# A change to a kernel

A Trainium2 kernel in raw Bass. Each change is traced through the code before it is run; then its result is given, and at the end why.

## The inputs

From the reference program:

~~~python
kernel_name = 'mk_early_fusion_d1_tok_img256_r4_36b31c'
~~~

The reference program's inputs, by name, type and shape:

~~~text
x: float32 [64, 64, 64, 64]
txt: float32 [64, 128, 64]
L0_tok_ln_q_w: float32 [64]
L0_tok_ln_q_b: float32 [64]
L0_tok_Wq: float32 [64, 64]
L0_tok_ln_kv_w: float32 [64]
L0_tok_ln_kv_b: float32 [64]
L0_tok_Wkv: float32 [128, 64]
L0_tok_proj_w: float32 [64, 64]
L0_tok_proj_b: float32 [64]
L0_attn_gamma: float32 [64]
L0_attn_beta: float32 [64]
L0_attn_Wq: float32 [64, 256]
L0_attn_Wk: float32 [64, 256]
L0_attn_Wv: float32 [64, 256]
L0_attn_Wg: float32 [64, 256]
L0_attn_bg: float32 [256]
L0_attn_Wo: float32 [256, 64]
L0_attn_bo: float32 [64]
L0_ffn_route_id: int32 [64]
L0_ffn_Wi: float32 [128, 64]
L0_ffn_bi: float32 [128]
L0_ffn_Wr: float32 [2, 16, 128, 128]
L0_ffn_br: float32 [2, 16, 128]
L0_ffn_Ws: float32 [2, 1, 128, 128]
L0_ffn_bs: float32 [2, 1, 128]
L0_ffn_Wo: float32 [64, 128]
L0_ffn_bo: float32 [64]
~~~

## The kernel

This version passes the check below. Parts that the changes do not touch are left out, as marked.

~~~python
from contextlib import ExitStack
import numpy as np
import concourse.bass as bass
from concourse import mybir
ALU = mybir.AluOpType
ACT = mybir.ActivationFunctionType
AX = mybir.AxisListType.X
F32 = mybir.dt.float32
F16 = mybir.dt.float16
I32 = mybir.dt.int32
NEWTON = 3
ROOT_FACTOR = 0.375
PAIRS, RING = 32, 4
P = 128
# ... lines 15 to 19 left out
def spread(ap, axis, count):
    ap = ap.unsqueeze(axis)
    shape = list(ap.shape)
    shape[axis] = count
    return ap.to_broadcast(shape)
# ... lines 25 to 31 left out
class Memory:
    def __init__(self, nc, stack, prefix=""):
        self.nc, self.stack, self.prefix = nc, stack, prefix
    def sb(self, name, shape, dtype=F32):
        return self.stack.enter_context(self.nc.sbuf_tensor(self.prefix + name, shape, dtype))
    def ps(self, name, shape, dtype=F32):
        return self.stack.enter_context(self.nc.psum_tensor(self.prefix + name, shape, dtype))
    def sem(self, name):
        return self.stack.enter_context(self.nc.semaphore(self.prefix + name))
# ... lines 41 to 43 left out
class SetupWeights:
    LOADS, SPLITS, OTHERS = 11, 8, 5
    FIRST, ALL = 13, 21
    def __init__(self, x, w, k, t, scratch, banks):
        C = 64
        self.x, self.w, self.k, self.bank = x, w, k, banks
# ... lines 50 to 66 left out
        self.vec, self.product, self.weights_moved = t.sem("vec"), t.sem("product"), t.sem("weights_moved")
# ... lines 68 to 94 left out
    def constants(self, pool):
# ... lines 96 to 103 left out
        pool.tensor_copy(self.k.ident16[:], self.k.ident[:]).then_inc(self.made, 1)
    def stepper(self, dve):
        def step(instruction):
            self.steps += 1
            instruction.then_inc(self.vec, 1)
            dve.wait_ge(self.vec, self.steps)
# ... lines 110 to 128 left out
    def prepare_split(self, dve):
# ... lines 130 to 132 left out
        split = [(self.k.w_qk[:, 0].rearrange("p (g a h c) -> p a g h c", g=4, a=2, h=2)[:, n],
# ... lines 134 to 142 left out
    def halves(self, dve, n, dst, src_of, scale=1.0):
        dve.wait_ge(self.product, n + 1)
        dve.tensor_scalar(dst[0:64, 0:64], src_of(0), scale, None, ALU.mult)
        dve.tensor_scalar(dst[64:128, 64:128], src_of(1), scale, None, ALU.mult).then_inc(self.weights_moved, 1)
# ... lines 147 to 154 left out
    def move_part(self, dve, n):
        step = self.stepper(dve)
        def copy(dst, src, scale=1.0):
            dve.wait_ge(self.product, n + 1)
            dve.tensor_scalar(dst, src, scale, None, ALU.mult).then_inc(self.weights_moved, 1)
        bank = self.bank[n % 2]
# ... lines 161 to 183 left out
    def turn_first(self, pe):
        pe.wait_ge(self.made, 2)
        pe.wait_ge(self.vec, self.FIRST)
        pe.transpose(self.next_bank(pe)[:, 0:128], self.wkv2[:].rearrange("p a b -> p (a b)"), self.k.ident[:]).then_inc(self.product, 1)
        pe.transpose(self.next_bank(pe)[:, 0:64], self.wq2[:].rearrange("p a b -> p (a b)"),
                     self.k.ident[0:64, 0:64]).then_inc(self.product, 1)
    def turn_part(self, pe, n):
        bank = self.next_bank(pe)
# ... lines 192 to 202 left out
        else:
            pe.wait_ge(self.vec, self.ALL)
            last = pe.transpose(bank[:, 0:32], self.brs[:], self.k.ident[0:32, 0:32])
        last.then_inc(self.product, 1)
def local_attention(nc, x, w, text_store, zT, k):
    ROOTING = 10
    with ExitStack() as stack:
# ... lines 210 to 224 left out
        top = t.sb("top", [P, 16])
        weight = t.sb("weight", [P, 256])
        inv = [t.sb(f"inv{i}", [P, 16]) for i in range(2)]
# ... lines 228 to 235 left out
        logit, var, half_sq, denom = l_bank[:, 0:256], l_bank[:, 256:324], l_bank[:, 324:392], l_bank[:, 392:408]
# ... lines 237 to 249 left out
        top_ready, shifted, exp_ready = t.sem("top_ready"), t.sem("shifted"), t.sem("exp_ready")
        weight_ready, denom_ready, inv_ready = t.sem("weight_ready"), t.sem("denom_ready"), t.sem("inv_ready")
        v_mm, wv_done, agg_part, agg_ready = t.sem("v_mm"), t.sem("wv_done"), t.sem("agg_part"), t.sem("agg_ready")
# ... lines 253 to 289 left out
        with nc.Block() as block:
# ... lines 291 to 320 left out
            def _(pool):
# ... lines 322 to 343 left out
                def normalise(u, half):
# ... lines 345 to 347 left out
                    pool.tensor_tensor(agg_n[:].rearrange("p (g d) -> p g d", d=8),
                                       agg[:].rearrange("p (g d) -> p g d", d=8),
                                       spread(inv[half][:], 2, 8), ALU.mult).then_inc(agg_n_ready, 1)
                def weigh_text(r):
# ... lines 352 to 354 left out
                    pool.tensor_tensor(part, part, spread(k.gamma_row[:], 1, 2), ALU.mult).then_inc(text_weighted, 1)
                    pool.wait_ge(text_weighted, r + 1)
                    pool.tensor_tensor(part, part, spread(k.beta_row[:], 1, 2), ALU.add).then_inc(text_done, 1)
                def second_text_part(m):
                    pool.wait_ge(text_hi, m + 1)
                    pool.tensor_tensor(text_split[m][:, :, 1, :], k.h_tok[:, 16 * m:16 * m + 16, 2, :], text_split[m][:, :, 0, :],
                                       ALU.subtract).then_inc(text_split_ready, 1)
# ... lines 362 to 380 left out
            def _(act):
                load_half(act, x, k, 0, 0, 0)
                load_half(act, x, k, 0, 0, 1)
                def reorder(r, slot, half, i):
                    s2 = slot % 2
                    act.wait_ge(x_loaded[s2][half], 16 * (r // 2) + 16)
                    if i == 0:
                        wait(act, v_mm, 8 * (r - RING) + 4 * half + 4)
# ... lines 389 to 393 left out
                def square_pixels(r, slot, half, img, part):
# ... lines 395 to 397 left out
                    bank = square_banks(r, half, part)[img]
# ... lines 399 to 410 left out
                def affine_means(r):
# ... lines 412 to 414 left out
                    act.activation(q_hatT[:], q_bank[:, 0:256], ACT.Identity, bias=k.lnq_b[:, 0:1],
                                   scale=k.lnq_w[:, 0:1]).then_inc(q_hatT_ready, 1)
                def move_queries(r, slot):
                    wait(act, kq_done, 8 * (r - 2) + 8)
                    act.wait_ge(q_mm, r + 1)
                    act.activation(q[slot % 2][:].rearrange("p a b -> p (a b)"), q_bank[:, 256:512], ACT.Copy).then_inc(q_ready, 1)
                def exponential(u):
                    act.wait_ge(shifted, u + 1)
                    act.activation(logit, logit, ACT.Exp).then_inc(exp_ready, 1)
                def turned(u):
                    act.wait_ge(agg_turned, u + 1)
                    wait(act, proj_mm, u)
                    act.activation(aggT[:], token_bank(u)[:, 0:P], ACT.Copy).then_inc(aggT_ready, 1)
                def first_text_part(m):
                    act.wait_ge(text_done, 8 * m + 8)
                    act.wait_ge(feat_done, 2 * PAIRS)
                    act.wait_ge(v_mm, 4 * (2 * PAIRS - 4))
                    act.activation(text_split[m][:, :, 0, :], k.h_tok[:, 16 * m:16 * m + 16, 2, :], ACT.Copy).then_inc(text_hi, 1)
                def move_text(m, a):
                    act.wait_ge(text_turned, 2 * m + a + 1)
                    act.wait_ge(v_mm, 4 * (2 * PAIRS - 6))
                    act.wait_ge(feat_done, 2 * PAIRS)
                    act.activation(zT[:, 16 * m + 8 * a:16 * m + 8 * a + 8, 2 * P:3 * P], text_bank, ACT.Copy).then_inc(text_moved, 1)
                def normalise_text(b):
                    act.wait_ge(text_ready, 1)
                    act.activation(k.h_tok[:, b, 2, :], k.h_tok[:, b, 2, :], ACT.Identity, bias=text_shift[:, b:b + 1],
                                   scale=text_rstd[:, b:b + 1]).then_inc(text_normed, 1)
# ... lines 442 to 510 left out
            def _(pe):
                last = [None, None]
                def tile_pair(banks, slot, half, n, weights):
                    for img in range(2):
                        block = slice(64 * img, 64 * img + 64)
                        for side in range(2):
                            last[img] = pe.matmul(banks[img][64 * side:64 * side + 64, n % 8], patch_tile(slot, half, n, img, side),
# ... lines 518 to 533 left out
                def prepare_b(r):
                    pe.wait_ge(q_hat_ready, r + 1)
                    for half in range(2):
                        last = pe.transpose(q_bank[:, P * half:P * half + P], q_hat[:, P * half:P * half + P], k.ident[:])
# ... lines 538 to 550 left out
                def values(u, slot, half, i):
                    if u < LATE or 4 * (u - LATE) + i < 3:
                        wait(pe, wv_done, min(4 * u + i, 4 * LATE))
                        if u >= LATE and i > 0:
                            pe.wait_ge(summed_squares[i - 1], 4 * PAIRS)
                    else:
                        pe.wait_ge(wv_done, 4 * u + i - 2)
                    bank = value_bank(u, i)
                    for j in range(4):
                        last = pe.matmul(bank[:, j, :], patches(slot, half, i, j), k.w_v[:],
                                         start=True, stop=True)
                    last.then_inc(v_mm, 1)
# ... lines 563 to 569 left out
                def turn(u):
# ... lines 571 to 573 left out
                    pe.transpose(token_bank(u)[:, 0:P], agg_n[:], k.ident[:]).then_inc(agg_turned, 1)
                def project(u, slot, half):
                    pe.wait_ge(aggT_ready, u + 1)
                    bank = token_bank(u)
                    pe.matmul(bank[:, P:2 * P], aggT[:], k.w_proj[:], start=True, stop=False)
                    pe.matmul(bank[:, P:2 * P], feat_ch[slot][:, half, :], k.mean_ident[:], start=False, stop=True).then_inc(proj_mm, 1)
                def sum_last(half, i):
                    pe.wait_ge(wv_done, 4 * LAST + i + 1)
                    pe.wait_ge(kq_done, 4 * LAST + 4)
                    for n in range(4 * i, 4 * i + 4):
                        last = pe.matmul(last_sum, k.ident[:], wv[half][:, n], start=(n == 0), stop=(n == 15))
                    if i == 3:
                        last.then_inc(last_summed, 1)
                def body(r, slot, halves=(0, 1)):
                    for half in halves:
# ... lines 589 to 596 left out
                        if unit_in(u - 1):
                            values(u - 1, prev, other, 0)
# ... lines 599 to 602 left out
                        if unit_in(u - 1):
                            values(u - 1, prev, other, 1)
                        if unit_in(u):
                            keys(u, slot, half, 3)
                        if unit_in(u - 1):
                            values(u - 1, prev, other, 2)
# ... lines 609 to 618 left out
                        if unit_in(u - 1):
                            values(u - 1, prev, other, 3)
# ... lines 621 to 628 left out
                def empty(slot):
                    values(LAST, at(slot, -1), 1, 0)
                    turn_text(2, 0)
                    values(LAST, at(slot, -1), 1, 1)
                    values(LAST, at(slot, -1), 1, 2)
                    turn_text(2, 1)
                    values(LAST, at(slot, -1), 1, 3)
# ... lines 636 to 645 left out
                pe.wait_ge(setup.vec, 3)
# ... lines 647 to 674 left out
            def _(dve):
# ... lines 676 to 706 left out
                def normalise_means(r, slot):
                    view = "p (g c) -> p g c"
                    dve.wait_ge(rstd_ready, r + 1)
                    dve.scalar_tensor_tensor(out=q_hat[:].rearrange(view, g=4), in0=q_bank[:, 256:512].rearrange(view, g=4),
                                             scalar=ROOT_FACTOR / 16, in1=spread(rstd[slot % 2][:, 32:34].rearrange("p g m -> p (g m)"), 2, 64),
                                             op0=ALU.mult, op1=ALU.mult).then_inc(q_hat_ready, 1)
                def score(u, r, slot, half, i):
                    dve.wait_ge(k_mm, 4 * u + i + 1)
                    dve.wait_ge(q_ready, r + 1)
                    dve.tensor_tensor(kq[:, 4 * i:4 * i + 4, :], k_bank[i % 2][:],
                                      spread(q[slot % 2][:, half, :], 1, 4), ALU.mult).then_inc(kq_done, 1)
                def sum_scores(u, part):
# ... lines 719 to 721 left out
                    dve.tensor_reduce(logit[:, P * part:P * part + P],
                                      kq[:, 8 * part:8 * part + 8].rearrange("p n (h d) -> p (n h) d", d=8), AX, ALU.add).then_inc(logits_raw, 1)
                def scale_logits(u, slot, half):
                    dve.wait_ge(logits_raw, 2 * u + 2)
                    rs = rstd[slot % 2][:, 16 * half:16 * half + 16].rearrange("p g m -> p (g m)")
                    dve.tensor_tensor(logit.rearrange("p (a h) -> p a h", h=8), logit.rearrange("p (a h) -> p a h", h=8),
                                      spread(rs, 2, 8), ALU.mult).then_inc(logits_ready, 1)
                def find_top(u):
                    dve.wait_ge(logits_ready, u + 1)
                    dve.tensor_reduce(top[:], logit.rearrange("p (n g) -> p g n", g=16), AX, ALU.max).then_inc(top_ready, 1)
                def shift(u):
                    dve.wait_ge(top_ready, u + 1)
                    dve.tensor_tensor(logit.rearrange("p (n g) -> p n g", g=16), logit.rearrange("p (n g) -> p n g", g=16),
                                      spread(top[:], 1, 16), ALU.subtract).then_inc(shifted, 1)
                def weights(u, slot, half):
                    dve.wait_ge(exp_ready, u + 1)
                    wait(dve, wv_done, 4 * u)
                    rs = rstd[slot % 2][:, 16 * half:16 * half + 16].rearrange("p g m -> p (g m)")
                    dve.tensor_tensor(weight[:].rearrange("p (a h) -> p a h", h=8), logit.rearrange("p (a h) -> p a h", h=8),
                                      spread(rs, 2, 8), ALU.mult).then_inc(weight_ready, 1)
                def denominators(u):
                    dve.wait_ge(exp_ready, u + 1)
                    dve.tensor_reduce(denom, logit.rearrange("p (n g) -> p g n", g=16), AX, ALU.add).then_inc(denom_ready, 1)
                def invert(u, half):
                    dve.wait_ge(denom_ready, u + 1)
                    wait(dve, agg_n_ready, u - 1)
                    dve.reciprocal(inv[half][:], denom).then_inc(inv_ready, 1)
                def weigh(u, half, i):
                    dve.wait_ge(v_mm, 4 * u + i + 1)
                    dve.wait_ge(weight_ready, u + 1)
                    wait(dve, agg_ready, u - 1)
                    dve.tensor_tensor(wv[half][:, 4 * i:4 * i + 4, :].rearrange("p n (h d) -> p (n h) d", d=8),
                                      value_bank(u, i)[:].rearrange("p n (h d) -> p (n h) d", d=8),
                                      spread(weight[:, 64 * i:64 * i + 64], 2, 8), ALU.mult).then_inc(wv_done, 1)
# ... lines 756 to 788 left out
                def divide_last(half):
# ... lines 790 to 792 left out
                    dve.tensor_tensor(agg_n[:].rearrange("p (g d) -> p g d", d=8), last_sum.rearrange("p (g d) -> p g d", d=8),
                                      spread(inv[half][:], 2, 8), ALU.mult).then_inc(agg_n_ready, 1)
                def body(r, slot, halves=(0, 1)):
                    for half in halves:
# ... lines 797 to 807 left out
                        if now:
                            score(u, r, slot, half, 0)
# ... lines 810 to 818 left out
                        if now:
                            score(u, r, slot, half, 1)
# ... lines 821 to 826 left out
                        if now:
                            score(u, r, slot, half, 2)
# ... lines 829 to 848 left out
                        if now:
                            score(u, r, slot, half, 3)
# ... lines 851 to 865 left out
                score(0, 0, 0, 0, 0)
                for r in range(18, 25):
                    measure_text(r)
                score(0, 0, 0, 0, 1)
                for r in range(25, PAIRS):
                    measure_text(r)
                score(0, 0, 0, 0, 2)
                sum_scores(0, 0)
                score(0, 0, 0, 0, 3)
                text_roots()
                body(0, 0, (1,))
                over_pairs(body, 1)
def tied_scores(nc, zT, h_half, h_stores, h_source, k):
    GROUPS, CHUNKS, TEXT = 16, 12, 4
# ... lines 880 to 894 stand in the diff
        projected, moved_a, moved_v, summed = t.sem("projected"), t.sem("moved_a"), t.sem("moved_v"), t.sem("summed")
        vec, exp_ready, att_turned, att_used = t.sem("vec"), t.sem("exp_ready"), t.sem("att_turned"), t.sem("att_used")
        h_loaded = t.sem("h_loaded")
        PARTS = (2, 0, 1)
        UNITS = [(g, j) for j in PARTS for g in range(4)]
        TURNS = {2: (4, 5), 3: (6, 7), 5: (8,), 6: (9, 10), 7: (11,)}
        def by_vector(u):
# ... lines 902 to 907 left out
        def place(m):
            return PARTS[m // 4], GROUPS * (m % 4)
        def per_token(tile, m):
            j, b = place(m)
            return tile[:].rearrange("p (j b) -> p j b", j=2)[:, j, b:b + GROUPS].unsqueeze(2).to_broadcast([P, GROUPS, 64])
        def move(eng, u, a, done, op):
            eng.wait_ge(projected, 16 * u + a + 1)
            wait(eng, summed, u - 1)
            for kind in range(2):
                last = op(qk[u % 2][:, kind, :, :, 4 * a:4 * a + 4],
                          bank[a % 4][:, :, kind].rearrange("p s h c -> p c h s"))
            last.then_inc(done, 1)
        with nc.Block() as block:
            @block.sync
            def _(sp):
# ... lines 923 to 925 left out
                sp.wait_ge(centred, CHUNKS - TEXT)
# ... lines 927 to 929 left out
            def _(pool):
                for n in range(CHUNKS - TEXT):
                    z = normed[(n + TEXT) % 3]
                    pool.wait_ge(scaled, n + 1)
                    pool.tensor_tensor(z[:], z[:], spread(k.gamma_row[:], 1, GROUPS), ALU.mult).then_inc(weighted, 1)
                    pool.wait_ge(weighted, n + 1)
                    pool.tensor_tensor(z[:], z[:], spread(k.beta_row[:], 1, GROUPS), ALU.add).then_inc(norm_ready, 1)
            @block.tensor
            def _(pe):
                def turn(m):
                    pe.wait_ge(split_ready, m - TEXT + 1)
                    for a in range(2):
                        wait(pe, z_moved, 2 * (m - TEXT - 1) + a + 1)
                        for i in range(8):
                            last = pe.transpose(turn_bank[a][:, i, :], split[m % 2][:, 8 * a + i].rearrange("p s c -> p (s c)"), k.ident16[:])
                        last.then_inc(turned, 1)
                def project(u, part_of):
                    g, j = UNITS[u]
                    for s in range(16 * part_of, 16 * part_of + 16):
                        a = s // 4
                        if s % 16 == 0:
                            wait(pe, z_moved, 2 * (4 * PARTS.index(j) + part_of - TEXT) + 2)
# ... lines 952 to 954 left out
                        for part in range(2):
                            last = pe.matmul(bank[a % 4][:, s % 4].rearrange("p k h c -> p (k h c)"),
                                             zT[:, s, P * j:P * j + P], k.w_qk[:, part, P * g:P * g + P],
# ... lines 958 to 960 left out
                def score_sums(u, first, count):
# ... lines 962 to 965 left out
                    for c in range(first, first + count):
                        for h in range(2):
                            last = pe.matmul(s_bank[64 * h:64 * h + 64, g], q[:, 0, c, h], q[:, 1, c, h],
# ... lines 969 to 971 left out
                pe.matmul(s_bank[:].rearrange("p g t -> p (g t)"), k.ident[0:1, :], k.ident[0:1, 1:2].to_broadcast([1, 256]),
# ... lines 973 to 975 left out
                for u in range(1, len(UNITS)):
                    for n in range(4):
                        project(u, n)
                    score_sums(u - 1, 0, 8)
                    for m in TURNS.get(u, ())[:1]:
                        turn(m)
                    score_sums(u - 1, 8, 16)
                    for m in TURNS.get(u, ())[1:]:
# ... lines 984 to 992 stand in the diff
                    wait(act, norm_ready, m - TEXT + 1)
                    wait(act, turned, 2 * (m - TEXT - 1))
                    act.activation(split[m % 2][:, :, 0, :], normed[m % 3][:], ACT.Copy).then_inc(hi_ready, 1)
                def move_turned(m):
                    j, b = place(m)
                    for a in range(2):
                        act.wait_ge(turned, 2 * (m - TEXT) + a + 1)
                        act.activation(zT[:, b + 8 * a:b + 8 * a + 8, P * j:P * j + P], turn_bank[a][:], ACT.Copy).then_inc(z_moved, 1)
                def moves(u, columns):
                    for a in columns:
                        move(act, u, a, moved_a, lambda o, i: act.activation(o, i, ACT.Copy, scale=1.0 / 64))
# ... lines 1004 to 1022 left out
                move_turned(8)
                moves(6, (0, 1, 2))
                first_part(10)
                moves(6, by_scalar(6)[3:])
                move_turned(9)
                first_part(11)
                move_turned(10)
                moves(7, by_scalar(7))
# ... lines 1031 to 1038 stand in the diff
                def step(instruction):
                    instruction.then_inc(rooting, 1)
                    count[0] += 1
                    dve.wait_ge(rooting, count[0])
                def centre(m):
                    j, b = place(m)
                    if m >= TEXT + 3:
                        dve.wait_ge(split_ready, m - TEXT - 2)
                    dve.tensor_tensor(normed[m % 3][:], k.h_tok[:, b:b + GROUPS, j, :], per_token(mean, m), ALU.subtract).then_inc(centred, 1)
                def scale(m):
                    z = normed[m % 3]
                    dve.wait_ge(centred, m - TEXT + 1)
                    dve.tensor_tensor(z[:], z[:], per_token(rstd, m), ALU.mult).then_inc(scaled, 1)
                def second_part(m):
                    dve.wait_ge(hi_ready, m - TEXT + 1)
                    dve.tensor_tensor(split[m % 2][:, :, 1, :], normed[m % 3][:], split[m % 2][:, :, 0, :],
                                      ALU.subtract).then_inc(split_ready, 1)
# ... lines 1056 to 1080 left out
                scale(4)
# ... lines 1082 to 1084 left out
                scale(5)
                centre(6)
                scale(6)
# ... lines 1088 to 1094 left out
                scale(7)
# ... lines 1096 to 1103 left out
                scale(8)
# ... lines 1105 to 1107 left out
                scale(9)
# ... lines 1109 to 1115 left out
                scale(10)
# ... lines 1117 to 1119 left out
                scale(11)
                moves(6, (11,))
                second_part(10)
                moves(6, (15,))
                moves(7, (3,))
                second_part(11)
                moves(7, (7, 11, 15))
# ... lines 1127 to 1160 stand in the diff
        rstd = [t.sb(f"ffn_rstd{i}", [P, 2 * CH]) for i in range(2)]
        normed = [t.sb(f"ffn_normed{i}", [P, CH, 64]) for i in range(4)]
        split = [t.sb(f"ffn_split{i}", [P, CH, 2, 64], F16) for i in range(4)]
        v_bank = t.ps("value_bank", [P, 2, 256])
        g_bank = t.ps("gate_bank", [P, 64, CH])
# ... lines 1166 to 1173 stand in the diff
        hi_ready, split_ready, z_turned, z_moved = t.sem("hi_ready"), t.sem("split_ready"), t.sem("z_turned"), t.sem("z_moved")
        h_stored, joined, bias_joined = t.sem("h_stored"), t.sem("joined"), t.sem("bias_joined")
        late_centred, late_split, late_moved = t.sem("late_centred"), t.sem("late_split"), t.sem("late_moved")
        expert_turned, expert_moved = t.sem("expert_turned"), t.sem("expert_moved")
        late_r_bank = g_bank[:].rearrange("p t l -> p (t l)").rearrange("p (l c) -> p l c", c=64)
        late_z_bank = dict(zip(range(19, CHUNKS), [b[:].rearrange("p a b -> p (a b)").bitcast(F16).rearrange("p (l t) -> p l t", t=P)
                                                   for b in (o_bank[2], o_bank[3], v_bank, o_bank[0], o_bank[1])]))
        expert_bank = z_bank[:].rearrange("p l t -> p (l t)").bitcast(F32).rearrange("p (e c) -> p e c", e=4)
        def over_chunks(body):
            for n in range(CHUNKS):
                body(n, n % 2)
        def room(m):
            return m % 2 if m < CHUNKS - 4 else (m + 2) % 4
        def inside(n):
            return 0 <= n < CHUNKS
        z_tokens = zT[:].rearrange("p b l -> p (b l)").rearrange("p (t l) -> p t l", l=192)
        zcols = zT[:].rearrange("p b l -> p (b l)").rearrange("p (t l) -> p l t", l=192)
        z_rows = zT[:].rearrange("p b l -> p (b l)").rearrange("p (t l) -> p t l", l=192)
        with nc.Block() as block:
            @block.sync
            def _(sp):
                sp.dma_start(k.w_exp[:, :, 0:P], experts).then_inc(k.experts_loaded, 16)
                for n in range(0, CHUNKS, 4):
                    sp.wait_ge(added, n + 4)
                    sp.dma_start(h_store[:, n * CH:n * CH + 4 * CH, :], h_half[:, n * CH:n * CH + 4 * CH, :]).then_inc(h_stored, 16)
                sp.wait_ge(h_stored, 16 * (CHUNKS // 4))
            @block.gpsimd
            def _(pool):
                def bias_part(n):
                    part = h_half[:, 64 * n:64 * n + 64, :]
                    pool.tensor_tensor(part, part, spread(k.attn_bo_row[:], 1, 64), ALU.add).then_inc(biased, 1)
                bias_part(0)
                for n in range(2):
                    pool.tensor_tensor(k.w_shared[:, n, :], k.w_shared[:, n, :], k.ident[:], ALU.add).then_inc(joined, 1)
                pool.wait_ge(joined, 2)
                pool.wait_ge(k.experts_loaded, 16)
                for n in range(2):
                    part = k.w_exp[:, 16 * n:16 * n + 16, 0:P]
                    pool.tensor_tensor(part, part, spread(k.w_shared[:, n, :], 1, 16), ALU.add).then_inc(joined, 1)
# ... lines 1213 to 1215 left out
                def second_part(m):
                    pool.wait_ge(hi_ready, m + 1)
                    part = split[room(m)]
                    pool.tensor_tensor(part[:, :, 1, :], normed[room(m)][:], part[:, :, 0, :], ALU.subtract).then_inc(split_ready, 1)
                def centre(m):
                    pool.wait_ge(measured, 4 * m + 4)
                    mean = k.stats[:, 4 * m:4 * m + 4, :, 1].rearrange("p g m -> p (g m)")
                    pool.tensor_tensor(normed[room(m)][:], h_half[:, m * CH:m * CH + CH, :], spread(mean, 2, 64),
                                       ALU.subtract).then_inc(late_centred, 1)
# ... lines 1225 to 1234 left out
            def _(pe):
                def project_values(n, a):
                    wait(pe, v_ready, 4 * n + a)
                    for i in range(2):
                        for part in range(2):
                            last = pe.matmul(v_bank[:, i], zcols[:, n * CH + 2 * a + i, :], k.w_vg[:, part, 0:256],
                                             start=(part == 0), stop=(part == 1))
                    last.then_inc(v_mm, 1)
                def project_gates(n, q):
                    half, side = q // 2, q % 2
                    wait(pe, gate_ready, 4 * n + q)
                    for part in range(2):
                        last = pe.matmul(g_bank[:], k.w_vg[:, part, 256 + P * half:256 + P * half + P],
                                         z_tokens[:, 64 * side:64 * side + 64, n * CH:n * CH + CH],
                                         start=(part == 0), stop=(part == 1))
                    last.then_inc(g_mm, 1)
                def mix(n, par, unit):
                    half, first = unit // 2, unit % 2 * (CH // 2)
                    pe.wait_ge(v_ready, 4 * n + 4)
                    wait(pe, gated_ready, UNITS * (n - 1) + unit + 1)
                    for i in range(CH // 2):
                        for h in range(4):
                            head = 4 * half + h
                            last = pe.matmul(o_bank[unit][32 * h:32 * h + 32, i], v[par][:, first + i, 32 * head:32 * head + 32],
                                             k.att_blocks[:, head], start=True, stop=True)
                    last.then_inc(mixed, 1)
                def output(n, par):
                    pe.wait_ge(gated_ready, UNITS * n + UNITS)
                    bank = r_bank
                    if n == CHUNKS - 1:
                        pe.wait_ge(gate_ready, 4 * CHUNKS)
                        bank = late_r_bank
                    else:
                        wait(pe, added, n)
                    for i in range(CH):
                        for half in range(2):
                            for side in (slice(0, 64), slice(64, 128)):
                                last = pe.matmul(bank[side, i], gatedT[par][:, half, i, side], k.attn_wo[:, half],
                                                 start=(half == 0), stop=(half == 1))
                    last.then_inc(out_mm, 1)
                def turn_experts(a):
                    pe.wait_ge(joined, 3 + a // 4)
                    wait(pe, expert_moved, a)
                    for i in range(4):
                        last = pe.transpose(expert_bank[:, i], k.w_exp[:, 4 * a + i, 0:P], k.ident[:])
                    last.then_inc(expert_turned, 1)
                def turn_normed(m, par):
                    pe.wait_ge(split_ready, m + 1)
                    if m == 0:
                        pe.wait_ge(expert_moved, 8)
                    wait(pe, z_moved, m)
                    for i in range(CH):
                        last = pe.transpose(z_bank[:, i, :], split[par][:, i].rearrange("p s c -> p (s c)"), k.ident16[:])
                    last.then_inc(z_turned, 1)
                def turn_late(m):
                    for i in range(CH):
                        last = pe.transpose(late_z_bank[m][:, i, :], split[room(m)][:, i].rearrange("p s c -> p (s c)"), k.ident16[:])
# ... lines 1292 to 1299 stand in the diff
                        if a == 2 and inside(n - 2):
                            output(n - 2, par)
                        if a == 3 and inside(n - 6):
                            turn_normed(n - 6, par)
                        if a < 3 and 3 <= n and 3 * (n - 3) + a < 8:
                            turn_experts(3 * (n - 3) + a)
                over_chunks(body)
                for unit in range(UNITS):
# ... lines 1308 to 1322 left out
            def _(act):
                def values(n, par, a):
                    act.wait_ge(v_mm, 4 * n + a + 1)
                    wait(act, mixed, 4 * (n - 2) + 4)
                    act.activation(v[par][:, 2 * a:2 * a + 2], v_bank[:], ACT.Copy, scale=1.0 / 64).then_inc(v_ready, 1)
                def open_gates(n, par, q):
                    half, side = q // 2, q % 2
                    act.wait_ge(g_mm, 4 * n + q + 1)
                    wait(act, gated_ready, UNITS * (n - 2) + UNITS)
                    act.activation(gate[par][:, half, 64 * side:64 * side + 64], g_bank[:], ACT.Sigmoid, bias=k.bg_col[:, half:half + 1],
                                   scale=1.0 / 64).then_inc(gate_ready, 1)
                def move_experts(a):
                    act.wait_ge(expert_turned, a + 1)
                    act.activation(k.w_exp[:, 4 * a:4 * a + 4, 0:P], expert_bank, ACT.Copy).then_inc(expert_moved, 1)
                def first_part(m):
                    act.wait_ge(norm_ready, m + 1)
                    if m not in (20, 21):
                        wait(act, z_turned, m - 1 if m < 20 else m - 3)
                    act.activation(split[room(m)][:, :, 0, :], normed[room(m)][:], ACT.Copy).then_inc(hi_ready, 1)
                def move_normed(m):
                    act.wait_ge(z_turned, m + 1)
                    act.activation(z_rows[:, :, m * CH:m * CH + CH], z_bank[:].rearrange("p l t -> p t l"), ACT.Copy).then_inc(z_moved, 1)
                def move_late(m):
                    act.wait_ge(z_turned, m + 1)
# ... lines 1347 to 1354 stand in the diff
                            move_normed(n - 7)
                        if a == 3 and inside(n - 5):
                            first_part(n - 5)
                over_chunks(body)
                move_normed(17)
                first_part(19)
                move_normed(18)
                move_late(19)
                for m in range(20, CHUNKS):
# ... lines 1364 to 1368 left out
            def _(dve):
# ... lines 1370 to 1374 left out
                def multiply(n, par, unit):
                    half, first = unit // 2, unit % 2 * (CH // 2)
                    dve.wait_ge(gate_ready, 4 * n + 2 * half + 2)
                    wait(dve, out_mm, n - 1)
                    dve.wait_ge(mixed, UNITS * n + unit + 1)
                    dve.tensor_tensor(gatedT[par][:, half, first:first + CH // 2], o_bank[unit][:],
                                      gate[par][:, half].rearrange("p t i -> p i t")[:, first:first + CH // 2], ALU.mult).then_inc(gated_ready, 1)
                def add(n):
                    dve.wait_ge(out_mm, n + 1)
                    dve.wait_ge(biased, n // 8 + 1)
                    bank = r_bank[:] if n < CHUNKS - 1 else late_r_bank
                    dve.tensor_tensor(h_half[:, n * CH:n * CH + CH, :], h_half[:, n * CH:n * CH + CH, :], bank, ALU.add).then_inc(added, 1)
                def measure(n, i):
                    dve.wait_ge(added, n + 1)
                    group = n * (CH // 2) + i
                    dve.bn_stats(k.stats[:, group:group + 1].rearrange("p g m s -> p (g m s)"),
                                 h_half[:, n * CH + 2 * i:n * CH + 2 * i + 2, :].rearrange("p m c -> p c m")).then_inc(measured, 1)
                def roots(g, part):
                    if part == 0:
                        dve.wait_ge(measured, 8 * g + 8)
                        step(dve.tensor_scalar(var[:], k.stats[:, CH * g:CH * g + CH, :, 2].rearrange("p g m -> p (g m)"), 1.0 / 64, EPS,
# ... lines 1396 to 1401 left out
                def centre(m):
# ... lines 1403 to 1405 left out
                    dve.tensor_tensor(normed[room(m)][:], h_half[:, m * CH:m * CH + CH, :], spread(mean, 2, 64), ALU.subtract).then_inc(centred, 1)
                def scale(m):
                    dve.wait_ge(centred, m + 1)
                    dve.wait_ge(rstd_ready, m // 2 + 1)
                    dve.tensor_tensor(normed[room(m)][:], normed[room(m)][:], spread(rstd[m // 2 % 2][:, m % 2 * CH:m % 2 * CH + CH], 2, 64),
                                      ALU.mult).then_inc(norm_ready, 1)
                def late_scale(m):
# ... lines 1413 to 1417 left out
                    part = normed[room(m)]
                    dve.tensor_tensor(part[:], part[:], spread(rstd4[:, CH * (m - 20):CH * (m - 20) + CH], 2, 64), ALU.mult).then_inc(norm_ready, 1)
                def late_second_part(m):
                    dve.wait_ge(hi_ready, m + 1)
                    part = split[room(m)]
                    dve.tensor_tensor(part[:, :, 1, :], normed[room(m)][:], part[:, :, 0, :], ALU.subtract).then_inc(late_split, 1)
                def body(n, par):
                    for a in range(4):
                        if inside(n - 4) and n % 2 == 0:
                            roots((n - 4) // 2, a)
                        if inside(n - 1):
                            multiply(n - 1, 1 - par, a)
                        if a == 1 and inside(n - 5):
                            centre(n - 5)
                        if a == 2 and inside(n - 5):
                            scale(n - 5)
# ... lines 1434 to 1441 left out
                scale(19)
# ... lines 1443 to 1446 left out
                dve.wait_ge(measured, 4 * CHUNKS)
# ... lines 1448 to 1453 left out
                for m in range(20, CHUNKS):
# ... lines 1455 to 1458 left out
                dve.tensor_copy(z_rows[:, :, 22 * CH:22 * CH + CH], late_z_bank[22].rearrange("p l t -> p t l")).then_inc(late_moved, 1)
def feed_forward(nc, zT, h_dram, out, k):
    B, L, RING = 64, 384, 4
    with ExitStack() as stack:
# ... lines 1463 to 1467 left out
        bank = [[t.ps(f"ff_bank{n}_{i}", [P, 512]) for i in range(2)] for n in range(4)]
# ... lines 1469 to 1486 left out
        with nc.Block() as block:
# ... lines 1488 to 1513 left out
            def _(pe):
                def layer(n, b, slot):
                    par = slot % 2
                    dst = bank[n][par]
                    wait(pe, relu[n], b - 1)
                    if n == 0:
                        tokens = zT.rearrange("p (b a) l -> p b a l", a=2)[:, bass.ds(b, 1)]
# ... lines 1521 to 1523 left out
                    else:
                        pe.wait_ge(relu[n - 1], b + 1)
                        pe.wait_ge(selected, b + 1)
                        last = pe.matmul(dst[:, 0:L], w_sel[slot][:, n - 1, 0:P], hid[n - 1][par][:], start=True, stop=True)
                    last.then_inc(mm[n], 1)
                def last_layer(b, slot):
                    pe.wait_ge(relu[2], b + 2)
                    wait(pe, final_ready, b - 2)
                    for row in range(2):
                        for j in range(3):
                            for side in range(2):
                                last = pe.matmul(bank[3][slot // 2][64 * side:64 * side + 64, 192 * row + 64 * j:192 * row + 64 * j + 64],
                                                 hid[2][slot + row][:, P * j + 64 * side:P * j + 64 * side + 64], k.ffn_wo[:],
# ... lines 1537 to 1546 left out
            def _(act):
                def relu_of(n, b, slot):
                    par = slot % 2
                    act.wait_ge(mm[n], b + 1)
                    wait(act, mm[n + 1], b - 1 if n == 0 else b - 3)
                    bias = k.bi[:, 0:1] if n == 0 else w_sel[slot][:, n - 1, P:P + 1]
                    act.activation(hid[n][par if n == 0 else slot][:], bank[n][par][:, 0:L], ACT.Relu, bias=bias,
                                   scale=1.0 / 64 if n == 0 else 1.0).then_inc(relu[n], 1)
# ... lines 1555 to 1560 left out
            def _(dve):
                def hidden(b, slot):
                    par = slot % 2
                    dve.wait_ge(mm[1], b + 1)
                    wait(dve, mm[2], b - 1)
                    dve.tensor_scalar(hid[1][par][:], bank[1][par][:, 0:L], w_sel[slot][:, 0, P:P + 1], 0.0,
                                      ALU.add, ALU.max).then_inc(relu[1], 1)
                def finish(b, slot):
                    pair = slot // 2
                    dve.wait_ge(res_ready[pair], count(16, b, slot))
                    dve.tensor_tensor(res[pair][:], res[pair][:], spread(k.ffn_bo_row[:], 1, 6), ALU.add).then_inc(res_biased, 2)
# ... lines 1572 to 1575 left out
                    dve.tensor_tensor(final[pair][:], bank[3][pair][:, 0:384].rearrange("p (j c) -> p j c", j=6),
# ... lines 1577 to 1583 left out
class Kept:
    def __init__(self, m):
        sb = m.sb
        self.ident, self.ident16, self.parity = sb("ident", [P, P]), sb("ident16", [P, P], F16), sb("parity", [P, 2])
# ... lines 1588 to 1593 left out
        self.bg_col, self.attn_wo = sb("bg_col", [P, 2]), sb("attn_wo", [P, 2, 64])
        self.w_qk, self.w_vg = sb("w_qk", [P, 2, 512], F16), sb("w_vg", [P, 2, 512], F16)
        self.wi_hi, self.wi_lo, self.ffn_wo = sb("wi_hi", [P, P], F16), sb("wi_lo", [P, P], F16), sb("ffn_wo", [P, 64])
# ... lines 1597 to 1600 left out
def early_fusion(nc, x, w, out):
    B, L, C = 64, 384, 64
# ... lines 1603 to 1605 left out
    with ExitStack() as outer:
# ... lines 1607 to 1609 left out
        k.h_tok = tokens_buffer[:].rearrange("p (b j c) -> p b j c", j=3, c=C)
        h_half = tokens_buffer[:].rearrange("p (l c) -> p l c", c=C)
        zT = m.sb("zT", [P, B, L], F16)
        room = zT[:].rearrange("p b l -> p (b l)").bitcast(F32)
        with ExitStack() as early:
            t = Memory(nc, early)
            k.x_half = [[room[:, 2048 * (2 * i + n):2048 * (2 * i + n) + 2048] for n in range(2)] for i in range(2)]
            k.first_pixels = room[:, 8192:12288].rearrange("p (i a h w b) -> p i a h w b", i=4, a=2, h=2, b=2)
# ... lines 1618 to 1623 stand in the diff
        tied_output(nc, zT, h_half, h2_dram.rearrange(halves, a=2), w["ffn_Wr"].rearrange("l e o i -> o (l e) i"), k)
        z2 = zT[:].rearrange("p b l -> p (b l)").rearrange("p (t l) -> p t l", t=P)
        feed_forward(nc, z2, h2_dram, out, k)
_OUT = (64, 384, 64)
def kernel(**inputs):
    from concourse import bacc
    from concourse.bass_utils import run_bass_kernel_spmd
# ... lines 1631 to 1641 left out
~~~

## The check

Each version is built for the chip and then run in the instruction-level simulator with its race detector on. The run must end, and the outputs must be finite and agree with the reference within bounds. A version can fail by a data race, a semaphore race, a deadlock, NaN or inf, wrong values, a read of memory that it has not written, or a refusal by the build. The simulator fills memory that was never written with NaN and refuses most reads of bytes that still belong to an earlier tile.

## Change 1, to the kernel above

~~~diff
--- before.py
+++ after.py
@@ -880,15 +880,19 @@
     with ExitStack() as stack:
         t = Memory(nc, stack)
         var, root, half_sq, rstd, mean = (t.sb(n, [P, 128]) for n in ("attn_var", "attn_root", "attn_half_sq", "attn_rstd", "attn_mean"))
-        normed = [t.sb(f"attn_normed{i}", [P, GROUPS, 64]) for i in range(3)]
-        split = [t.sb(f"attn_split{i}", [P, GROUPS, 2, 64], F16) for i in range(2)]
+        normed = [k.first_room[:, 1024 * i:1024 * i + 1024].rearrange("p (b c) -> p b c", c=64) for i in range(3)]
+        split = [k.first_room[:, 3072:4096].bitcast(F16).rearrange("p (b s c) -> p b s c", s=2, c=64),
+                 t.sb("attn_split1", [P, GROUPS, 2, 64], F16)]
         qk = [t.sb(f"qk{i}", [P, 2, 32, 2, 64]) for i in range(2)]
         score, top, denom, inv = t.sb("score", [P, 4, 64]), t.sb("stop", [P, 4]), t.sb("sdenom", [P, 4]), t.sb("sinv", [P, 4])
         att2 = t.sb("att2", [P, 4, 64, 2])
         bank = [t.ps(f"qk_bank{i}", [P, 4, 2, 2, 32]) for i in range(4)]
         s_bank = t.ps("score_bank", [P, 4, 64])
         turn_bank = [t.ps(f"attn_turn{i}", [P, 8, P], F16) for i in range(2)]
-        t_bank = [b[:].rearrange("p s k h c -> p (s k h c)") for b in bank]
+        att_bank = t.ps("att_bank", [P, 4, P])
+        first_values = [b[:].rearrange("p s k h c -> p (s k h c)").rearrange("p (i c) -> p i c", i=2) for b in bank]
+        first_gates = [b[:].rearrange("p i t -> p (i t)").bitcast(F32).rearrange("p (t l) -> p t l", l=8) for b in turn_bank]
+        z_tokens = zT[:].rearrange("p b l -> p (b l)").rearrange("p (t l) -> p t l", l=192)
         stored, rooting = t.sem("stored"), t.sem("rooting")
         centred, scaled, weighted, norm_ready = t.sem("centred"), t.sem("scaled"), t.sem("weighted"), t.sem("norm_ready")
         hi_ready, split_ready, turned, z_moved = t.sem("hi_ready"), t.sem("split_ready"), t.sem("turned"), t.sem("z_moved")
@@ -984,9 +988,21 @@
                         turn(m)
                     score_sums(u - 1, 24, 8)
                 score_sums(len(UNITS) - 1, 0, 32)
-                pe.wait_ge(vec, 6)
+                pe.wait_ge(z_moved, 2 * (CHUNKS - TEXT))
+                for a in range(4):
+                    for i in range(2):
+                        for part in range(2):
+                            last = pe.matmul(first_values[a][:, i], z_tokens[:, :, 2 * a + i], k.w_vg[:, part, 0:256],
+                                             start=(part == 0), stop=(part == 1))
+                    last.then_inc(k.v_mm, 1)
+                for side in range(2):
+                    for part in range(2):
+                        last = pe.matmul(first_gates[side], k.w_vg[:, part, 256:256 + P], z_tokens[:, 64 * side:64 * side + 64, 0:8],
+                                         start=(part == 0), stop=(part == 1))
+                    last.then_inc(k.g_mm, 1)
+                pe.wait_ge(vec, 5)
                 for g in range(4):
-                    pe.transpose(t_bank[g][:, 0:P], att2[:, g].rearrange("p t a -> p (t a)"), k.ident[:]).then_inc(att_turned, 1)
+                    pe.transpose(att_bank[:, g], att2[:, g].rearrange("p t a -> p (t a)"), k.ident[:]).then_inc(att_turned, 1)
             @block.scalar
             def _(act):
                 def first_part(m):
@@ -1031,8 +1047,19 @@
                 move_turned(11)
                 for u in range(8, len(UNITS)):
                     moves(u, by_scalar(u))
-                act.wait_ge(vec, 3)
-                act.activation(score[:], score[:], ACT.Exp).then_inc(exp_ready, 1)
+                def first_value(a):
+                    act.wait_ge(k.v_mm, a + 1)
+                    act.activation(k.first_v[:, 2 * a:2 * a + 2], first_values[a], ACT.Copy, scale=1.0 / 64).then_inc(k.v_ready, 1)
+                first_value(0)
+                first_value(1)
+                act.wait_ge(vec, 2)
+                act.activation(score[:], score[:], ACT.Exp, scale=32 ** -0.5 * 384 ** -0.5).then_inc(exp_ready, 1)
+                first_value(2)
+                first_value(3)
+                for side in range(2):
+                    act.wait_ge(k.g_mm, side + 1)
+                    act.activation(k.first_gate[:, 0, 64 * side:64 * side + 64], first_gates[side], ACT.Sigmoid, bias=k.bg_col[:, 0:1],
+                                   scale=1.0 / 64).then_inc(k.gate_ready, 1)
             @block.vector
             def _(dve):
                 count = [0]
@@ -1127,34 +1154,29 @@
                 for u in range(8, len(UNITS)):
                     moves(u, by_vector(u))
                 dve.wait_ge(summed, len(UNITS))
-                scale_of = 32 ** -0.5 * 384 ** -0.5
-                dve.tensor_scalar(score[:], s_bank[:], scale_of, None, ALU.mult).then_inc(vec, 1)
+                dve.tensor_reduce(top[:], s_bank[:], AX, ALU.max).then_inc(vec, 1)
                 dve.wait_ge(vec, 1)
-                dve.tensor_reduce(top[:], score[:], AX, ALU.max).then_inc(vec, 1)
-                dve.wait_ge(vec, 2)
-                dve.tensor_tensor(score[:], score[:], spread(top[:], 2, 64), ALU.subtract).then_inc(vec, 1)
+                dve.tensor_tensor(score[:], s_bank[:], spread(top[:], 2, 64), ALU.subtract).then_inc(vec, 1)
                 dve.wait_ge(exp_ready, 1)
                 dve.tensor_reduce(denom[:], score[:], AX, ALU.add).then_inc(vec, 1)
+                dve.wait_ge(vec, 3)
+                dve.reciprocal(inv[:], denom[:]).then_inc(vec, 1)
                 dve.wait_ge(vec, 4)
-                dve.reciprocal(inv[:], denom[:]).then_inc(vec, 1)
-                dve.wait_ge(vec, 5)
                 for a in range(2):
                     last = dve.tensor_tensor(att2[:, :, :, a], score[:], spread(inv[:], 2, 64), ALU.mult)
                 last.then_inc(vec, 1)
-                for g in range(4):
-                    dve.wait_ge(att_turned, g + 1)
-                    for h in range(2):
-                        last = dve.tensor_tensor(k.att_blocks[:, 2 * g + h].rearrange("p (s a) -> p s a", a=2),
-                                                 spread(t_bank[g][:, 64 * h:64 * h + 64], 2, 2),
-                                                 spread(k.parity[:], 1, 64), ALU.mult)
-                    last.then_inc(att_used, 1)
+                dve.wait_ge(att_turned, 4)
+                for half in range(2):
+                    dve.tensor_tensor(k.att_blocks[:, 4 * half:4 * half + 4].rearrange("p g (s a) -> p (g s) a", a=2),
+                                      spread(att_bank[:, 2 * half:2 * half + 2].rearrange("p g t -> p (g t)"), 2, 2),
+                                      spread(k.parity[:], 1, 256), ALU.mult).then_inc(att_used, 1)
 def tied_output(nc, zT, h_half, h_store, experts, k):
     CH, CHUNKS = 8, 24
     UNITS = 4
     with ExitStack() as stack:
         t = Memory(nc, stack)
-        v = [t.sb(f"v{i}", [P, CH, 256]) for i in range(2)]
-        gate = [t.sb(f"gate{i}", [P, 2, P, CH]) for i in range(2)]
+        v = [k.first_v, t.sb("v1", [P, CH, 256])]
+        gate = [k.first_gate, t.sb("gate1", [P, 2, P, CH])]
         gatedT = [t.sb(f"gatedT{i}", [P, 2, CH, P]) for i in range(2)]
         var4, root4, half_sq4, rstd4 = (t.sb(n, [P, 4 * CH]) for n in ("ffn_var", "ffn_root", "ffn_half_sq", "ffn_rstd4"))
         var, root, half_sq = var4[:, 0:2 * CH], root4[:, 0:2 * CH], half_sq4[:, 0:2 * CH]
@@ -1166,8 +1188,7 @@
         o_bank = [t.ps(f"o_bank{i}", [P, CH // 2, P]) for i in range(UNITS)]
         r_bank = t.ps("r_bank", [P, CH, 64])
         z_bank = t.ps("z_bank", [P, CH, P], F16)
-        v_mm, g_mm, v_ready = t.sem("v_mm"), t.sem("g_mm"), t.sem("v_ready")
-        gate_ready = t.sem("gate_ready")
+        v_mm, g_mm, v_ready, gate_ready = k.v_mm, k.g_mm, k.v_ready, k.gate_ready
         mixed, gated_ready = t.sem("mixed"), t.sem("gated_ready")
         out_mm, added, biased, measured = t.sem("out_mm"), t.sem("added"), t.sem("biased"), t.sem("measured")
         rooting, rstd_ready, centred, norm_ready = t.sem("rooting"), t.sem("rstd_ready"), t.sem("centred"), t.sem("norm_ready")
@@ -1292,8 +1313,10 @@
                     last.then_inc(z_turned, 1)
                 def body(n, par):
                     for a in range(4):
-                        project_values(n, a)
-                        project_gates(n, a)
+                        if n > 0:
+                            project_values(n, a)
+                        if n > 0 or a > 1:
+                            project_gates(n, a)
                         if a < 2 and inside(n - 1):
                             mix(n - 1, 1 - par, 2 * a)
                             mix(n - 1, 1 - par, 2 * a + 1)
@@ -1347,8 +1370,10 @@
                     act.activation(z_rows[:, :, m * CH:m * CH + CH], late_z_bank[m].rearrange("p l t -> p t l"), ACT.Copy).then_inc(z_moved, 1)
                 def body(n, par):
                     for a in range(4):
-                        values(n, par, a)
-                        open_gates(n, par, a)
+                        if n > 0:
+                            values(n, par, a)
+                        if n > 0 or a > 1:
+                            open_gates(n, par, a)
                         if a < 3 and 3 <= n and 3 * (n - 3) + a < 8:
                             move_experts(3 * (n - 3) + a)
                         if a == 0 and inside(n - 7):
@@ -1618,6 +1643,10 @@
             k.x_loaded = [[t.sem(f"x_loaded{i}_{n}") for n in range(2)] for i in range(2)]
             local_attention(nc, x, w, h_dram[:, 2 * P:3 * P, :], zT, k)
         k.att_blocks = m.sb("att_blocks", [P, 8, P])
+        k.first_room = m.sb("first_room", [P, 4096])
+        k.first_v = k.first_room[:, 0:2048].rearrange("p (l c) -> p l c", c=256)
+        k.first_gate = k.first_room[:, 2048:4096].rearrange("p (h t l) -> p h t l", h=2, l=8)
+        k.v_mm, k.g_mm, k.v_ready, k.gate_ready = m.sem("v_mm"), m.sem("g_mm"), m.sem("v_ready"), m.sem("gate_ready")
         stores = [(h_dram[:, P * j:P * j + P, :].rearrange("b t c -> t b c"), k.h_tok[:, :, j, :]) for j in range(2)]
         tied_scores(nc, zT, h_half, stores, h_dram.rearrange(halves, a=2), k)
         k.w_exp = m.sb("w_exp", [P, 32, P + 1])
~~~

### Trace

1. Hunks in order.
- Tied-scores allocation: `normed` and `split[0]` become views of `k.first_room`. `t_bank` goes. `att_bank`, `first_values` (on `qk_bank0..3`), `first_gates` (on `attn_turn0..1`) and `z_tokens` arrive.
- Tensor tail: values and gates of chunk 0 (v_mm +4, g_mm +2), then `vec` 5 instead of 6, transposes into `att_bank`.
- Scalar tail: four `first_value` calls, Exp with a scale, two sigmoids.
- Vector tail: softmax without the scaling pass, and two wide `att_blocks` writes.
- `tied_output`: `v[0]`, `gate[0]` and four semaphores come from `k`. Chunk 0 skips four value steps and gate steps 0 and 1 on PE and on ACT.
- `early_fusion`: allocates `first_room` and the four semaphores in the outer scope.

2. Space. Old `normed` is 3 x 1024 x 4 = 12 KiB and one `split` is 16 x 2 x 64 x 2 = 4 KiB. `first_room` is 4096 x 4 = 16 KiB, so `tied_scores` does not grow. `tied_output` drops v0 (8 KiB) and gate0 (8 KiB), again no growth. `feed_forward` now carries 16 KiB more. Its allocations are left out, but the tiles it prints (`hid` of 384 columns, `w_sel` of about 129-column rows, `res` and `final` of six 64s) take less in all than the v, gate and gatedT tiles that `tied_output` frees. No refusal is seen.

3. PSUM: do eight banks suffice, and is each matmul output inside one? There are four qk banks of 2 KiB, `s_bank` of 1 KiB, two turn banks of 2 KiB, and `att_bank` of 4 x 128 x 4 = 2 KiB. If `s_bank` were not padded, `turn_bank[0]` would share its bank. The Trainium skill's PSUM page says a 2-byte transpose clears the bank's written bits, which would have broken the running score sums of the passing version. So each tensor stands on its own bank: 4 + 1 + 2 + 1 = 8, exactly full. `tied_output` itself uses eight (v, g, four o, r, z), so the outer scope holds none. `first_gates[side]` is 64 x 8 fp32 = 2 KiB, one bank; `first_values[a][:, i]` is 256 fp32, half a bank.

4. Views. `first_room[:, 3072:4096].bitcast(F16)` has 2048 elements = 16 x 2 x 64. `normed[i]` is 1024 = 16 x 64. `first_v` covers 0:2048 as 8 x 256; `first_gate` covers 2048:4096 as 2 x 128 x 8. `normed[m % 3][:]` and `split[m % 2][:, :, 0, :]` index views as they did tiles.

5. Does `first_v` overwrite `normed[0]` or `normed[1]` while something reads them? The last reader of any normed slot is `second_part(11)` on DVE, which incs `split_ready` to 8. `turn(11)` waits `split_ready` 11 - 4 + 1 = 8 and incs `turned`; ACT waits it in `move_turned(11)`, raising `z_moved` to 16. PE waits `z_moved` 2 * (12 - 4) = 16 before the first `v_mm`, and `first_value` waits `v_mm`. Pool's writes precede through `norm_ready`. The overlap is ordered. `first_gate[:, 0]` lies at 2048:3072, which is `normed[2]`, under the same chain. Half 1, over `split[0]`, is written only in the next block.

6. Are the inputs of the new matmuls written? The image columns of `zT` are written by `move_turned(4..11)`, two incs each, 16 in all, and PE waits 16. The text columns were moved in `local_attention`, an earlier block. `z_tokens[:, :, 2a+i]` is the same expression as the later `zcols` column for n = 0. `k.w_vg` and `k.bg_col` belong to `Kept`. The lines that fill them are left out; nothing printed in `tied_output` fills them either, and `SetupWeights` runs in `local_attention`.

7. Are the reused banks drained? `first_gates` overwrites turn banks that ACT reads in `move_turned`; `z_moved` 16 counts both reads of m = 10 and m = 11. `first_values[a]` overwrites a qk bank read by ACT or DVE in `move` for u = 11. Those moves build `qk[1]`, and `score_sums(11, 0, 32)` contracts over it with all 64 sequence columns, so PE has to hold both move counts before it. The wait lines (962-965) are left out, yet every column is an operand there. `score_sums` precedes the new matmuls on PE.

8. Accumulation: in `first_values`, i = 0 part 0 clears the bank, part 1 adds; i = 1 part 0 clears again, after i = 0 is complete, and part 1 adds on its own columns. Only bits are cleared, so i = 0's data stays. `first_gates` runs part 0 then part 1 over the whole bank. The operands are fp16, K = 128, N = 256 and 512, all legal.

9. `vec` by hand: max gives 1; DVE waits 1; subtract gives 2; ACT waits 2 and runs Exp; DVE waits `exp_ready` 1; denom gives 3; DVE waits 3; reciprocal 4; DVE waits 4; `att2` 5; PE waits 5. The numbers agree. exp(c * (s - max s)) equals the old value since c is positive. `s_bank` is the only PSUM operand of the subtract, with `top` in SBUF. PE writes other banks at that time.

10. Can the three engines lock? ACT runs `first_value(0)` and `(1)` before Exp, needing `v_mm` 2. PE reaches that after `z_moved` 16 and the score sums, neither of which needs `vec`. DVE waits for Exp. `g_mm` 1 and 2 come before PE's `vec` wait. No cycle exists.

11. `att_blocks`: block 4*half + gg, element s, takes flat index gg * 64 + s of `att_bank[:, 2*half:2*half+2]`, so g = 2*half + gg // 2 and h = gg % 2, the old 2g + h. Output, data and parity are all [128, 256, 2]. DVE waits `att_turned` 4, so no transpose is still writing that bank. `att_used` now ends at 2, and no printed line waits on it.

12. Counts in `tied_output`. At entry v_mm = v_ready = 4 and g_mm = gate_ready = 2. n = 0, a = 2: PE waits `gate_ready` 2, already met, then g_mm 3; ACT waits 3. a = 3 gives 4. n = 1: `project_values(1, 0)` waits `v_ready` 4, ACT `values(1)` waits `v_mm` 5. `mix(0)` waits `v_ready` 4, and `multiply(0)` waits `gate_ready` 2, then 4. At n = 2, `values` rewrites `v[0]` after `mixed` 4, and `open_gates` rewrites `gate[0]` after `gated_ready` 4. At n = 23 the totals are 96 each, so `gate_ready` 4 * CHUNKS is reached. Sigmoid for half 0 uses bias column 0, scale 1/64, as `open_gates` did.

13. Weighing. No count, overlap or shape disagrees. The riskiest new access is the write of `first_v` over `normed[0]` and `normed[1]`; `pe.wait_ge(z_moved, 2 * (CHUNKS - TEXT))` closes it. The remaining doubt lies in left-out lines: the score-sum waits and the bank drains they imply. The forecast is a pass.

Verdict before the run: it passes the check (chance of passing: 86 in 100).

### Result

The version passed the check. It also gave the right result on a Trainium2 chip.

## Why change 1 passed

A near version failed with a data race:

~~~text
PsumBankConflict: PSUM bank conflict (core 0): DVE READ(att_bank) and the earlier PE WRITE(att_bank) both use PSUM bank 7, partitions 0-31, and nothing orders them: the earlier instruction is PE instruction #9073 and engine DVE is only synchronized with PE instructions through #9071.
Prior Instruction I-21081 :  PE Matmult out=[dt.float32@att_bank_set+384:[[512, 128], [1, 128]]] in=[dt.float32@ident_set:[[128, 128], [1, 128]], dt.float32@att2_set+384:[[512, 128], [1, 128]]] start_tensor_calc=True stop_tensor_calc=True is_transpose=True tile_size=(128, 128) tile_position=(0, 0)  update:S[att_turned]++1
[cut]
~~~

From that version to this one:

~~~diff
--- before.py
+++ after.py
@@ -1166,6 +1166,6 @@
                     last = dve.tensor_tensor(att2[:, :, :, a], score[:], spread(inv[:], 2, 64), ALU.mult)
                 last.then_inc(vec, 1)
+                dve.wait_ge(att_turned, 4)
                 for half in range(2):
-                    dve.wait_ge(att_turned, 2 * half + 2)
                     dve.tensor_tensor(k.att_blocks[:, 4 * half:4 * half + 4].rearrange("p g (s a) -> p (g s) a", a=2),
                                       spread(att_bank[:, 2 * half:2 * half + 2].rearrange("p g t -> p (g t)"), 2, 2),
~~~

The place most easily broken is `att_bank`. It gathers four transposes into one PSUM bank, where the earlier `t_bank[g]` used a separate bank for each g. With one bank, any DVE read while PE still writes a later g is a conflict, even though the columns differ.

The near version waited `2 * half + 2`. At half 0 that is `att_turned` 2, which covers g = 0 and 1, the columns this half reads. The transposes for g = 2 and 3 could still be writing. The message shows this pair: DVE READ(att_bank) against PE instruction #9073, whose output starts at `att_bank_set+384`, so g = 3, with DVE synchronized only through #9071. That is two PE instructions short, matching a wait of 2 where 4 was needed.

`dve.wait_ge(att_turned, 4)` before the loop holds both reads until the last transpose has completed. PE makes no later write to this bank in the block. The rule is in the message and on the Trainium skill's PSUM page: two engines on one bank and quadrant collide even at disjoint columns, so guard by bank. In the kernel before the change, `dve.wait_ge(att_turned, g + 1)` was enough because each g had its own bank.

The trace in hindsight. The forecast was right. Step 11 decided it: "DVE waits `att_turned` 4, so no transpose is still writing that bank", the very line the near version lacks. Step 13 instead named the write of `first_v` over `normed` as the riskiest access; step 5's chain for it recounts correctly, with `split_ready` 8 and `z_moved` 16.

No printed line makes a step false. Recounted: 4 + 1 + 2 + 1 = 8 banks, `vec` ending at 5, v_mm 4 and g_mm 2 at entry to `tied_output`.

Step 7 rested on left-out waits before the score sums, step 6 on left-out weight loads, and step 2 on left-out `feed_forward` allocations. The pass settles the bank drain and the weights in the simulator and the space in the build, and the chip run gave the right result.

To carry over. When a change gathers outputs from several PSUM banks into one, recheck each reader's wait: it must cover every write by another engine to that bank and quadrant that can still be in flight, not only the columns it reads.
